# A change to a kernel

A Trainium2 kernel in Tile for eight cores. Each change is traced through the code before it is run; then its result is given, and at the end why.

## The kernel

This version passes the check below.

~~~python
import numpy as np
import ml_dtypes
import concourse.bass as bass
import concourse.tile as tile
from concourse import mybir
from concourse.masks import make_identity
BF = mybir.dt.bfloat16
F32 = mybir.dt.float32
ACT = mybir.ActivationFunctionType
ALU = mybir.AluOpType
AX = mybir.AxisListType
RG = [list(range(8))]
ALL = ("core_a", "core_b", "hbm")
NT = 8
E = 8
SL = 32
F = 176
EPS_LN = 1e-5
EPS_TOPK = 1e-20
BIG = 256.0
def input_shard_spec():
    return {
        "L0_attn_Wq": (None, ALL),
        "L0_attn_Wk": (None, ALL),
        "L0_attn_Wv": (None, ALL),
        "L0_attn_bq": (ALL,),
        "L0_attn_bk": (ALL,),
        "L0_attn_bv": (ALL,),
        "L0_ffn_w_gate_up": (ALL, None, None),
        "L0_ffn_w_down": (ALL, None, None),
    }
def _bf(a):
    return np.ascontiguousarray(a, dtype=np.float32).astype(ml_dtypes.bfloat16)
CB_LT, CB_ON = 0, 128
def _const_bf():
    lt = (np.arange(128)[:, None] < np.arange(128)[None, :]).astype(np.float32)
    ones = np.full((128, 128), 1.0 / 256.0)
    return _bf(np.concatenate([lt, ones], axis=1))
def _const_iota():
    v = np.repeat(np.arange(SL) - BIG, 4 * E)
    return _bf(np.broadcast_to(v[None, :], (128, SL * 4 * E)))
def _const_head():
    betas = np.linspace(np.log2(1.0 / 32.0), np.log2(1.0 / 512.0), 8)
    g = 1.0 - np.exp2(betas)
    i = np.arange(128)
    out = np.zeros((8, 128, 132), np.float64)
    for h in range(8):
        d = (i[None, :] - i[:, None]).astype(np.float64)
        out[h, :, 0:128] = np.where(d >= 0, (g[h] ** -(i + 1.0))[:, None], 0.0)
        out[h, :, 128] = g[h] ** (i + 1.0)
        for r in range(3):
            out[h, :, 129 + r] = g[h] ** (127.0 - i + 128.0 * r)
    return out.reshape(8 * 128, 132).astype(np.float32)
def bc(ap, dims):
    return bass.AP(ap.tensor, ap.offset, [list(ap.ap[0])] + [list(d) for d in dims])
def kernel(tc: tile.TileContext, ins: dict, outs: list) -> None:
    nc = tc.nc
    x = ins["L0_attn_x"][:].flatten_outer_dims()
    out = outs[0][:].flatten_outer_dims()
    cb_d = nc.inline_tensor(_const_bf(), name="cbf")
    ci_d = nc.inline_tensor(_const_iota(), name="ciota")
    ch_d = nc.inline_tensor(_const_head(), name="chead")
    ET = mybir.EngineType
    with tc.sbuf_pool(name="sb", bufs=1) as sb, tc.psum_pool(name="ps", bufs=1) as ps:
        def mm(name, shape=(128, 512), dt=F32):
            return ps.tile(list(shape), dt, name=name, tag="mm", bufs=8)
        gw = sb.tile([64, 256], BF, name="gw")
        xt = [sb.tile([128, 4, 256], BF, name=f"xt{i}") for i in range(2)]
        xT = [sb.tile([128, 2, 512], BF, name=f"xT{i}") for i in range(2)]
        cb = sb.tile([128, 256], BF, name="cb")
        ci = sb.tile([128, SL, 4 * E], BF, name="ci")
        ch = sb.tile([128, 132], F32, name="ch")
        xo = sb.tile([128, 2, 128], BF, name="xo")
        wqkv = sb.tile([128, 2, 3, 32], BF, name="wqkv")
        bqkv = sb.tile([128, 3, 32], BF, name="bqkv")
        wgu = sb.tile([128, 2, E * 2 * F], BF, name="wgu")
        wdA = sb.tile([128, 1, E * 256], BF, name="wdA")
        wdB = sb.tile([128, 1, E * 256], BF, name="wdB")
        wsg = sb.tile([128, 2, 704], BF, name="wsg")
        wsd = sb.tile([128, 3, 256], BF, name="wsd")
        wgu_d = ins["L0_ffn_w_gate_up"][:].rearrange("e f h -> (e f) h")
        wd_d = ins["L0_ffn_w_down"][:].rearrange("e h f -> (e h) f")
        def load_wgu(p):
            nc.sync.dma_start_transpose(out=wgu[:, :, p * 704:(p + 1) * 704], in_=wgu_d[p * 704:(p + 1) * 704, :])
        order = tc.manual_schedule(engines={ET.PE, ET.Activation, ET.DVE, ET.Pool, ET.SP})
        order.__enter__()
        pid_dve = nc.vector.partition_id()
        pid_pe = nc.tensor.partition_id()
        fill = sb.tile([128, 512], BF, name="fill")
        negm = sb.tile([128, 1], BF, name="negm")
        eps_t = sb.tile([128, 1], F32, name="eps_t")
        nc.gpsimd.memset(fill[:], 0.0)
        def load_x(i, eng):
            eng.dma_start(out=xt[i][:], in_=x[512 * i:512 * i + 512, :].rearrange("(t p) h -> p t h", p=128))
        load_x(0, nc.sync)
        nc.scalar.dma_start(out=gw[:], in_=ins["L0_ffn_gate_w"][:])
        nc.scalar.preload_act_table_set("natural_log_exp_and_others")
        load_x(1, nc.sync)
        ident = sb.tile([128, 128], BF, name="ident")
        make_identity(nc, ident[:])
        nc.gpsimd.memset(negm[:], -1.0 / 256.0)
        nc.gpsimd.memset(eps_t[:], EPS_LN)
        pid_act = nc.scalar.partition_id()
        nc.scalar.dma_start(out=ch[:], in_=ch_d[bass.ds(pid_act * 128, 128), :])
        nc.gpsimd.dma_start(out=cb[:], in_=cb_d[:])
        nc.gpsimd.dma_start(out=ci[:], in_=ci_d[:].rearrange("p (s c) -> p s c", s=SL))
        for j, nm in enumerate(("Wq", "Wk", "Wv")):
            nc.gpsimd.dma_start(out=wqkv[:, :, j, :],
                                in_=ins["L0_attn_" + nm][:].rearrange("(k p) d -> p k d", p=128))
        load_wgu(0)
        nc.sync.dma_start_transpose(out=wdA[:], in_=wd_d[:, 0:128])
        nc.sync.dma_start_transpose(out=wdB[:], in_=wd_d[:, 48:176])
        for j, nm in enumerate(("bq", "bk", "bv")):
            nc.sync.dma_start(out=bqkv[:, j, :], in_=ins["L0_attn_" + nm][:].partition_broadcast(128))
        for p in range(1, 4):
            load_wgu(p)
        nc.sync.dma_start_transpose(out=wsg[:], in_=ins["L0_ffn_ws_gate_up"][:])
        for c, f0 in enumerate((0, 128, 224)):
            nc.sync.dma_start_transpose(out=wsd[:, c:c + 1, :], in_=ins["L0_ffn_ws_down"][:, f0:f0 + 128])
        lt = cb[:, CB_LT:CB_LT + 128]
        ones = cb[:, CB_ON:CB_ON + 128]
        Sbd = sb.tile([128, 2, 4, 32], BF, name="Sbd")
        nc.gpsimd.memset(Sbd[:], 0.0)
        pid_pool = nc.gpsimd.partition_id()
        mnp = [mm(f"mnp{i}", (128, 4)) for i in range(2)]
        mn = sb.tile([128, NT], F32, name="mn")
        def dummy(*n):
            w = mm("warm")
            for c in n:
                nc.tensor.matmul(w[:, 0:c], lhsT=fill[:, 0:128], rhs=fill[:, 0:c], start=True, stop=True)
        def means(i):
            for t in range(4):
                for k in range(2):
                    nc.tensor.matmul(mnp[i][:, t:t + 1], lhsT=xT[i][:, k, 128 * t:128 * t + 128], rhs=negm[:],
                                     start=(k == 0), stop=(k == 1))
        gj = sb.tile([64, 256], BF, name="gj")
        gmv = sb.tile([64, 1], F32, name="gmv")
        ghl = sb.tile([64, 2, 256], BF, name="ghl")
        sh = sb.tile([128, NT], F32, name="sh")
        def shift(i):
            nc.vector.tensor_scalar(sh[:, 4 * i:4 * i + 4], xt[i][:, :, 0], -0.0625, None, op0=ALU.mult)
        shift(0)
        nc.vector.tensor_scalar(gj[:], gw[:], 1.0 / 256.0, None, op0=ALU.mult, op1=ALU.add, accum_out=gmv[:])
        nc.vector.tensor_scalar(ghl[:, 0, :], gw[:], gmv[:, 0:1], None, op0=ALU.subtract)
        nc.vector.scalar_tensor_tensor(ghl[:, 1, :], in0=gw[:], scalar=gmv[:, 0:1], in1=ghl[:, 0, :],
                                       op0=ALU.subtract, op1=ALU.subtract)
        def turn(i):
            for k in range(2):
                for t in range(4):
                    nc.tensor.transpose(xtp[i][k][:, t, :], xt_(4 * i + t)[:, 128 * k:128 * k + 128], ident[:])
        def xt_(t):
            return xt[t // 4][:, t % 4, :]
        xtp = [[mm(f"xtp{i}{k}", (128, 4, 128), BF) for k in range(2)] for i in range(2)]
        gtp = mm("gtp", (128, 2, 2, 64), BF)
        dummy(512, 512, 256)
        turn(0)
        for q in range(2):
            for k in range(2):
                nc.tensor.transpose(gtp[:, q, k, :], ghl[:, q, 128 * k:128 * k + 128], ident[0:64, 0:64])
        turn(1)
        gT = sb.tile([128, 2, 2, 64], BF, name="gT")
        s2 = sb.tile([128, NT], F32, name="s2")
        dm = sb.tile([128, NT], F32, name="dm")
        var = sb.tile([128, NT], F32, name="var")
        rstd = sb.tile([128, NT], F32, name="rstd")
        nmr = sb.tile([128, NT], F32, name="nmr")
        lv = sb.tile([128, NT], F32, name="lv")
        junk = sb.tile([128, 256], BF, name="junk")
        def square(t):
            nc.scalar.activation(junk[:], xt_(t), ACT.Square, bias=sh[:, t:t + 1], scale=0.0625,
                                 accum_out=s2[:, t:t + 1])
        def var_of(i):
            c = slice(4 * i, 4 * i + 4)
            nc.gpsimd.tensor_scalar(dm[:, c], sh[:, c], 16.0, 0.0, op0=ALU.mult, op1=ALU.add)
            nc.gpsimd.tensor_tensor(dm[:, c], dm[:, c], mn[:, c], op=ALU.subtract)
            nc.gpsimd.tensor_tensor(dm[:, c], dm[:, c], dm[:, c], op=ALU.mult)
        def var_end(i):
            c = slice(4 * i, 4 * i + 4)
            nc.gpsimd.tensor_tensor(var[:, c], s2[:, c], dm[:, c], op=ALU.subtract)
        def rstd_of(i):
            c = slice(4 * i, 4 * i + 4)
            nc.scalar.activation(lv[:, c], var[:, c], ACT.Ln, bias=eps_t[:])
            nc.scalar.activation(rstd[:, c], lv[:, c], ACT.Exp, scale=-0.5)
        lg = [mm(f"lg{i}", (128, 4, 64)) for i in range(2)]
        def logits(i):
            for t in range(4):
                for q in range(4):
                    nc.tensor.matmul(lg[i][:, t, :], lhsT=xT[i][:, q % 2, t * 128:(t + 1) * 128],
                                     rhs=gT[:, q // 2, q % 2, :], start=(q == 0), stop=(q == 3))
        dve, act = nc.vector.tensor_copy, nc.scalar.copy
        def turned(i):
            for k in range(2):
                dve(xT[i][:, k, :], xtp[i][k][:].rearrange("p t c -> p (t c)"))
        def take_means(i):
            act(mn[:, 4 * i:4 * i + 4], mnp[i][:])
        for t in range(4):
            square(t)
        turned(0)
        shift(1)
        dve(gT[:], gtp[:])
        turned(1)
        means(0)
        logits(0)
        means(1)
        logits(1)
        square(4)
        take_means(0)
        var_of(0)
        var_end(0)
        square(5)
        take_means(1)
        var_of(1)
        square(6)
        rstd_of(0)
        square(7)
        t8 = sb.tile([128, NT, 8], F32, name="t8")
        mask = sb.tile([128, NT, E], BF, name="mask")
        posm = sb.tile([128, NT * E], BF, name="posm")
        P = sb.tile([128, SL, NT, E], BF, name="P")
        xn = sb.tile([128, NT, 256], BF, name="xn")
        qp = [mm(f"qp{b}", (128, 4, 3, 32)) for b in range(2)]
        posp = [mm(f"posp{i}", (128, 32)) for i in range(2)]
        def top(i):
            for t in range(4):
                nc.vector.max(out=t8[:, 4 * i + t, :], in_=lg[i][:, t, :])
            nc.vector.tensor_tensor(mask[:, 4 * i:4 * i + 4, :], lg[i][:, :, bass.ds(pid_dve * 8, 8)],
                                    bc(t8[:, 4 * i, 5:6], [[8, 4], [0, E]]), op=ALU.is_ge)
        def half(i):
            return mask[:, 4 * i:4 * i + 4, :].rearrange("p t e -> p (t e)")
        def slot_mm(i):
            nc.tensor.matmul(posp[i][:], lhsT=lt, rhs=half(i), start=True, stop=True)
        def slot(i):
            nc.vector.scalar_tensor_tensor(posm[:, 32 * i:32 * i + 32], in0=half(i), scalar=-BIG, in1=posp[i][:],
                                           op0=ALU.mult, op1=ALU.add)
        def onehot(i):
            nc.vector.tensor_tensor(P[:, :, 4 * i:4 * i + 4, :].rearrange("p s t e -> p s (t e)"),
                                    ci[:], bc(posm[:, 32 * i:32 * i + 1], [[0, SL], [1, 32]]),
                                    op=ALU.is_equal)
        def qkv_mm(b):
            for n in range(4):
                for k in range(2):
                    nc.tensor.matmul(qp[b][:, n].rearrange("p j d -> p (j d)"),
                                     lhsT=xT[b][:, k, n * 128:(n + 1) * 128], rhs=wc[:, k, :],
                                     start=(k == 0), stop=(k == 1))
        def norm(t, eng):
            if eng is nc.scalar:
                eng.activation(xn[:, t, :], xt_(t), ACT.Identity, bias=nmr[:, t:t + 1], scale=rstd[:, t:t + 1])
            else:
                eng.tensor_scalar(xn[:, t, :], xt_(t), mn[:, t:t + 1], rstd[:, t:t + 1], op0=ALU.add, op1=ALU.mult)
        top(0)
        slot_mm(0)
        slot(0)
        onehot(0)
        arg = sb.tile([128, NT, 70], F32, name="arg")
        ex = sb.tile([128, NT, 70], F32, name="ex")
        xg = sb.tile([128, 2, E, NT, SL], BF, name="xg")
        def gather(t, engs):
            gp = mm(f"gp{t}", (128, 2, E, SL))
            for k in range(2):
                nc.tensor.matmul(gp[:, k], lhsT=xn[:, t, k * 128:(k + 1) * 128],
                                 rhs=P[:, :, t, :].rearrange("p s e -> p e s"), start=True, stop=True)
            if len(engs) == 1:
                engs[0](xg[:, :, :, t, :], gp[:])
            else:
                for k in range(2):
                    engs[k](xg[:, k, :, t, :], gp[:, k])
        top(1)
        for t in (0, 1):
            norm(t, nc.gpsimd)
        dummy(512, 512, 512)
        gather(0, (act,))
        var_end(1)
        rstd_of(1)
        gather(1, (act,))
        slot_mm(1)
        for t in (2, 3):
            norm(t, nc.gpsimd)
        slot(1)
        onehot(1)
        wpm = sb.tile([128, 96], F32, name="wpm")
        wc = sb.tile([128, 2, 96], BF, name="wc")
        wp_ = mm("wmean", (128, 96))
        for k in range(2):
            nc.tensor.matmul(wp_[:], lhsT=ones, rhs=wqkv[:, k].rearrange("p j d -> p (j d)"),
                             start=(k == 0), stop=(k == 1))
        gather(2, (act,))
        nc.scalar.copy(wpm[:], wp_[:])
        gather(3, (act,))
        for t in (5, 7):
            norm(t, nc.gpsimd)
        for t in (4, 6):
            norm(t, nc.vector)
        nc.gpsimd.tensor_tensor(wc[:], wqkv[:].rearrange("p k j d -> p k (j d)"), bc(wpm[:], [[0, 2], [1, 96]]),
                                op=ALU.subtract)
        for t in (4, 5, 6, 7):
            gather(t, (dve,) if t in (4, 6) else (act,))
        nc.gpsimd.tensor_tensor(arg[:, :, 64:70], t8[:, :, 0:6], bc(t8[:, :, 0:1], [[8, NT], [0, 6]]),
                                op=ALU.subtract)
        nc.gpsimd.tensor_tensor(arg[:, :, 64:70], arg[:, :, 64:70], bc(rstd[:], [[1, NT], [0, 6]]), op=ALU.mult)
        for i in range(2):
            nc.vector.tensor_tensor(arg[:, 4 * i:4 * i + 4, 0:64], lg[i][:],
                                    bc(t8[:, 4 * i, 0:1], [[8, 4], [0, 64]]), op=ALU.subtract)
        nc.gpsimd.tensor_tensor(arg[:, :, 0:64], arg[:, :, 0:64], bc(rstd[:], [[1, NT], [0, 64]]), op=ALU.mult)
        nc.scalar.activation(ex[:], arg[:], ACT.Exp)
        nc.scalar.preload_act_table_set("silu_and_others")
        for hf in range(2):
            nc.scalar.dma_start(out=xo[:, hf, :],
                                in_=x[bass.ds((pid_act // 2) * 128 + 512 * hf, 128), bass.ds((pid_act % 2) * 128, 128)])
        wdAv = wdA[:, 0, :].rearrange("p (e h) -> p e h", e=E)
        wdBv = wdB[:, 0, :].rearrange("p (e h) -> p e h", e=E)
        hs = {}
        spare = []
        def bank(name, shape, dt=F32):
            if not spare:
                return mm(name, shape, dt)
            b = spare.pop(0)
            spare.append(b)
            ap = b[:].bitcast(dt)[:, 0:int(np.prod(shape[1:]))]
            names = "abcd"[:len(shape) - 1]
            return ap.rearrange(f"p ({' '.join(names)}) -> p {' '.join(names)}",
                                **{c: d for c, d in zip(names, shape[1:])})
        def gate_up(p, src, n, tag):
            for part in range(3):
                gu = bank(f"gu{tag}{p}{part}", (128, 2, 256))
                n_ = 112 if part == 1 else 128
                for half in range(2):
                    for k in range(2):
                        st_, sp_ = k == 0, k == 1
                        fo = half * F
                        if part < 2:
                            e = 2 * p + part
                            c0 = e * 352 + fo + (48 if part == 0 else 0)
                            nc.tensor.matmul(gu[0:n_, half, 0:n], lhsT=wgu[:, k, c0:c0 + n_], rhs=src(k, e),
                                             start=st_, stop=sp_)
                        else:
                            for q in range(2):
                                e = 2 * p + q
                                c0 = e * 352 + fo + (0 if q == 0 else 112)
                                nc.tensor.matmul(gu[64 * q:64 * q + 64, half, 0:n], lhsT=wgu[:, k, c0:c0 + 64],
                                                 rhs=src(k, e), start=st_, stop=sp_)
                hs[tag, p, part] = glu(gu[0:n_, 0, 0:n], gu[0:n_, 1, 0:n], n_, n, f"{tag}{p}{part}", tag[0])
        def glu(g, u, n_, n, nm, ring="m"):
            sg = sb.tile([128, 256], BF, name=f"sg{nm}", tag="sg" + ring, bufs=12)
            hh = sb.tile([128, 256], BF, name=f"hh{nm}", tag="hh" + ring, bufs=15)
            nc.scalar.activation(sg[0:n_, 0:n], g, ACT.Silu)
            nc.vector.tensor_tensor(hh[0:n_, 0:n], sg[0:n_, 0:n], u, op=ALU.mult)
            return hh
        def down(p, dst, n, tag, engs):
            yp = [bank(f"yp{tag}{2 * p + q}", (128, 2, 256)) for q in range(2)]
            halves = [(h, slice(h * 128, h * 128 + 128)) for h in range(n // 128)]
            for h, cs in halves:
                for q in range(2):
                    r = slice(64 * q, 64 * q + 64)
                    nc.tensor.matmul(yp[q][:, h, :], lhsT=hs[tag, p, 2][r, cs],
                                     rhs=(wdAv, wdBv)[q][r, 2 * p + q, :], start=(h == 0), stop=False,
                                     skip_group_check=True)
            for q in range(2):
                kk = 128 if q == 0 else 112
                for h, cs in halves:
                    nc.tensor.matmul(yp[q][:, h, :], lhsT=hs[tag, p, q][0:kk, cs],
                                     rhs=(wdBv, wdAv)[q][0:kk, 2 * p + q, :], start=False, stop=(h == n // 128 - 1),
                                     skip_group_check=True)
                engs[q](dst(2 * p + q), yp[q][:, 0:n // 128, :] if n > 128 else yp[q][:, 0, :])
        y = sb.tile([128, E, 2, 256], BF, name="y")
        def main_src(k, e):
            return xg[:, k, e].rearrange("p t s -> p (t s)")
        def main_dst(e):
            return y[:, e]
        xno = sb.tile([128, 2, 256], BF, name="xno")
        xoT = sb.tile([128, 2, 2, 128], BF, name="xoT")
        hsh = []
        def shared_t():
            xp = mm("xp", (128, 2, 2, 128), BF)
            for hf in range(2):
                for k in range(2):
                    nc.tensor.transpose(xp[:, k, hf, :], xno[:, hf, 128 * k:128 * k + 128], ident[:])
            nc.scalar.copy(xoT[:], xp[:])
        def shared_gate_up_mm(c):
            f0 = (0, 128, 224)[c]
            gu = mm(f"sgu{c}", (128, 2, 256))
            for half in range(2):
                for k in range(2):
                    c0 = 352 * half + f0
                    nc.tensor.matmul(gu[:, half, :], lhsT=wsg[:, k, c0:c0 + 128],
                                     rhs=xoT[:, k].rearrange("p a t -> p (a t)"), start=(k == 0), stop=(k == 1))
            return gu
        def shared_glu(c, gu):
            hsh.append(glu(gu[:, 0, :], gu[:, 1, :], 128, 256, f"s{c}"))
        qkv = sb.tile([128, 3, NT, 32], BF, name="qkv")
        qs = sb.tile([128, NT, 32], BF, name="qs")
        ksc = sb.tile([128, 3, NT, 32], BF, name="ksc")
        kqT = sb.tile([128, 4, 128], BF, name="kqT")
        sm = sb.tile([128, 2, 4, 128], BF, name="sm")
        ao = sb.tile([128, 8, 2, 32], BF, name="ao")
        def attn_qkv(b):
            for n in range(4):
                nc.vector.scalar_tensor_tensor(qkv[:, :, 4 * b + n, :], in0=qp[b][:, n],
                                               scalar=rstd[:, 4 * b + n:4 * b + n + 1], in1=bqkv[:],
                                               op0=ALU.mult, op1=ALU.add)
        def attn_prep():
            nc.gpsimd.tensor_scalar(qs[:], qkv[:, 0], ch[:, 128:129], 0.0, op0=ALU.mult, op1=ALU.add)
            for r_ in range(3):
                nc.gpsimd.tensor_scalar(ksc[:, r_], qkv[:, 1], ch[:, 129 + r_:130 + r_], 0.0,
                                        op0=ALU.mult, op1=ALU.add)
        def attn_transposes():
            tp = mm("tp", (128, 4, 128), BF)
            for b in range(2):
                nc.tensor.transpose(tp[:, b, :], qkv[:, 1, 4 * b:4 * b + 4, :].rearrange("p n d -> p (n d)"), ident[:])
            for b in range(2):
                nc.tensor.transpose(tp[:, 2 + b, :], qs[:, 4 * b:4 * b + 4, :].rearrange("p n d -> p (n d)"), ident[:])
            nc.scalar.copy(kqT[:], tp[:])
            Sp = mm("Sp", (128, 2, 32))
            for b in range(2):
                for n in range(1, 4):
                    for m in range(n):
                        nc.tensor.matmul(Sp[32 * n:32 * n + 32, b, :], lhsT=ksc[:, n - 1 - m, 4 * b + m, :],
                                         rhs=qkv[:, 2, 4 * b + m, :], start=(m == 0), stop=(m == n - 1))
            for n in range(1, 4):
                r = slice(32 * n, 32 * n + 32)
                nc.scalar.copy(Sbd[r, :, n, :], Sp[r, :, :])
        def attn_scores():
            scp = [mm(f"scp{n}", (128, 2, 128)) for n in range(4)]
            for b in range(2):
                for n in range(4):
                    r = slice(32 * n, 32 * n + 32)
                    nc.tensor.matmul(scp[n][:, b, :], lhsT=kqT[r, b, :], rhs=kqT[r, 2 + b, :], start=True, stop=True)
            for n in range(4):
                nc.vector.tensor_tensor(sm[:, :, n, :], scp[n][:], bc(ch[:, 0:128], [[0, 2], [1, 128]]), op=ALU.mult)
        def attn_out():
            ap = mm("ap", (128, 2, 4, 32))
            for b in range(2):
                nc.tensor.matmul(ap[:, b], lhsT=kqT[:, 2 + b, :], rhs=Sbd[:, b], start=(b == 0), stop=False,
                                 skip_group_check=True)
            for b in range(2):
                for n in range(4):
                    nc.tensor.matmul(ap[:, b, n, :], lhsT=sm[:, b, n, :], rhs=qkv[:, 2, 4 * b + n, :],
                                     start=False, stop=(b == 1 and n == 3), skip_group_check=True)
            for c in range(2):
                nc.scalar.copy(bc(ao[:, c, 0, 0:1], [[128, 4], [32, 2], [1, 32]]),
                               ap[:].rearrange("p b n d -> p n b d"))
        zs = sb.tile([128, NT], F32, name="zs")
        e6 = sb.tile([128, NT], F32, name="e6")
        rden = sb.tile([128, NT], F32, name="rden")
        cw = sb.tile([128, NT, E], F32, name="cw")
        comb = sb.tile([128, NT, E], BF, name="comb")
        Pw = sb.tile([128, 2, E, 4, SL], BF, name="Pw")
        S = sb.tile([128, 2, E, 128], BF, name="S")
        def combine():
            nc.vector.reduce_sum(zs[:], ex[:, :, 0:64], axis=AX.X)
            nc.vector.reduce_sum(e6[:], ex[:, :, 64:70], axis=AX.X)
            nc.vector.scalar_tensor_tensor(rden[:], in0=zs[:], scalar=EPS_TOPK, in1=e6[:], op0=ALU.mult, op1=ALU.add)
            nc.vector.reciprocal(rden[:], rden[:])
            nc.vector.reduce_max(mxf[:], cnt[:], axis=AX.X)
            nc.vector.tensor_scalar(mxi[:], mxf[:], 256.0, None, op0=ALU.mult)
            attn_prep()
            nc.gpsimd.tensor_tensor(cw[:], ex[:, :, bass.ds(pid_pool * 8, 8)], mask[:], op=ALU.mult)
            nc.gpsimd.tensor_tensor(comb[:], cw[:], bc(rden[:], [[1, NT], [0, E]]), op=ALU.mult)
        def own_rows():
            for hf in range(2):
                nc.gpsimd.tensor_copy(xno[:, hf, :],
                                      xn[:, bass.ds(pid_pool // 2 + 4 * hf, 1), :].rearrange("p o h -> p (o h)"))
        def weigh(hf, eng):
            eng.tensor_tensor(Pw[:, hf], P[:, :, 4 * hf:4 * hf + 4, :].rearrange("p s t e -> p e t s"),
                              bc(comb[:, 4 * hf, 0:1], [[1, E], [E, 4], [0, SL]]), op=ALU.mult)
            nc.sync.dma_start_transpose(out=S[:, hf], in_=Pw[:, hf].rearrange("p e t s -> p (e t s)"))
        def zero_rows():
            for e in range(0, E, 2):
                nc.gpsimd.memset(wdBv[0:16, e, :], 0.0)
        mxf = sb.tile([128, 1], F32, name="mxf")
        mxi = sb.tile([128, 1], mybir.dt.int32, name="mxi")
        cnt = mm("cnt", (128, 64))
        qkv_mm(0)
        qkv_mm(1)
        nc.tensor.matmul(cnt[:], lhsT=ones, rhs=mask[:].rearrange("p t e -> p (t e)"), start=True, stop=True)
        zero_rows()
        attn_qkv(0)
        attn_qkv(1)
        combine()
        gate_up(0, main_src, 256, "m")
        weigh(1, nc.gpsimd)
        gate_up(1, main_src, 256, "m")
        weigh(0, nc.vector)
        own_rows()
        nc.gpsimd.memset(wsd[0:32, 2, :], 0.0)
        gate_up(2, main_src, 256, "m")
        down(0, main_dst, 256, "m", (act, act))
        attn_transposes()
        gate_up(3, main_src, 256, "m")
        down(1, main_dst, 256, "m", (act, dve))
        attn_scores()
        shared_t()
        down(2, main_dst, 256, "m", (act, dve))
        attn_out()
        shared_glu(0, shared_gate_up_mm(0))
        down(3, main_dst, 256, "m", (dve, act))
        pb = sb.tile([128, NT, 256], BF, name="pb")
        def scatter(hf):
            op = [mm(f"op{hf}{g}", (128, 256)) for g in range(4)]
            for e in range(E):
                for g in range(4):
                    r = slice(32 * g, 32 * g + 32)
                    nc.tensor.matmul(op[g][:], lhsT=S[r, hf, e, :], rhs=y[r, e, hf, :],
                                     start=(e == 0), stop=(e == E - 1))
            return op
        def evacuate(hf, op):
            for g in range(4):
                (act if g % 2 else dve)(pb[:, 4 * hf + g, :], op[g][:])
        posf = sb.tile([128, 4 * E], F32, name="posf")
        P2 = sb.tile([128, SL, 4, E], BF, name="P2")
        Pw2 = sb.tile([128, E, 4, SL], BF, name="Pw2")
        S2 = sb.tile([128, E, 128], BF, name="S2")
        xg2 = sb.tile([128, 2, E, 4, SL], BF, name="xg2")
        y2 = sb.tile([128, E, 256], BF, name="y2")
        def extra_round(hf, n):
            nc.vector.tensor_scalar(posf[:], posm[:, 32 * hf:32 * hf + 32], float(-SL * n), None, op0=ALU.add)
            nc.vector.tensor_tensor(P2[:].rearrange("p s t e -> p s (t e)"), ci[:],
                                    bc(posf[:, 0:1], [[0, SL], [1, 32]]), op=ALU.is_equal)
            for t in range(4):
                gp = bank(f"gx{hf}{n}{t}", (128, 2, E, SL))
                for k in range(2):
                    nc.tensor.matmul(gp[:, k], lhsT=xn[:, 4 * hf + t, k * 128:(k + 1) * 128],
                                     rhs=P2[:, :, t, :].rearrange("p s e -> p e s"), start=True, stop=True)
                act(xg2[:, :, :, t, :], gp)
            nc.vector.tensor_tensor(Pw2[:], P2[:].rearrange("p s t e -> p e t s"),
                                    bc(comb[:, 4 * hf, 0:1], [[1, E], [E, 4], [0, SL]]), op=ALU.mult)
            for q in range(2):
                sp = bank(f"sx{hf}{n}{q}", (128, 4, 128), BF)
                for e in range(4):
                    nc.tensor.transpose(sp[:, e, :], Pw2[:, 4 * q + e].rearrange("p t s -> p (t s)"), ident[:])
                dve(S2[:, 4 * q:4 * q + 4, :], sp)
            for p in range(4):
                tag = f"x{hf}{n}"
                gate_up(p, lambda k, e: xg2[:, k, e].rearrange("p t s -> p (t s)"), 128, tag)
                down(p, lambda e: y2[:, e, :], 128, tag, (act, dve))
            for g in range(4):
                r = slice(32 * g, 32 * g + 32)
                ox = bank(f"ox{hf}{n}{g}", (128, 256))
                for e in range(E):
                    nc.tensor.matmul(ox, lhsT=S2[r, e, :], rhs=y2[r, e, :], start=(e == 0), stop=(e == E - 1))
                nc.vector.tensor_tensor(pb[:, 4 * hf + g, :], pb[:, 4 * hf + g, :], ox, op=ALU.add)
        def extra(hf):
            with tc.If(mx > SL):
                for n in range(1, 128 // SL):
                    extra_round(hf, n)
        ra = sb.tile([128, 8, 2, 32], BF, name="ra")
        rp = [sb.tile([128, 8, 128], BF, name=f"rp{hf}") for hf in range(2)]
        fo_ = [sb.tile([128, 128], BF, name=f"fo{hf}") for hf in range(2)]
        fa = [sb.tile([128, 8, 128], BF, name=f"fa{hf}") for hf in range(2)]
        def fin_a(hf):
            fin = mm(f"fin{hf}", (128, 128))
            nc.tensor.matmul(fin[:], lhsT=ident[:], rhs=xo[:, hf, :], start=True, stop=False)
            nc.tensor.matmul(fin[:], lhsT=ident[:], rhs=ra[:, bass.ds((pid_pe % 2) * 4, 4), hf, :], start=False, stop=False)
            return fin
        def fin_b(hf):
            for r in range(8):
                nc.tensor.matmul(fin[hf][:], lhsT=ident[:], rhs=rp[hf][:, r, :], start=False, stop=(hf == 1 and r == 7))
        def fin_c(hf):
            for c in range(3):
                nc.tensor.matmul(fin[hf][:], lhsT=hsh[c][:, 128 * hf:128 * hf + 128],
                                 rhs=wsd[:, c, bass.ds((pid_pe % 2) * 128, 128)], start=False, stop=(hf == 0 and c == 2))
        with tc.collective(replica_groups=RG, shared_outs=[ra[:], rp[0][:], rp[1][:], fa[0][:], fa[1][:]],
                           sems=5) as cc:
            s1, s2, s3, s4, s5 = cc.sems
            i1 = cc.remote_dma_broadcast_einops(ra[:].rearrange("p r a d -> p r (a d)"),
                                                ao[:].rearrange("p r a d -> p r (a d)"), remote_sem=s1,
                                                rearrange="R p S f -> S p R f")
            op = scatter(0)
            evacuate(0, op)
            op = scatter(1)
            spare += [mm(f"spare{i}") for i in range(2)]
            sgu = [shared_gate_up_mm(c) for c in (1, 2)]
            mx = nc.values_load(mxi[0:1, 0:1], engines=[ET.PE, ET.Activation, ET.DVE], min_val=0, max_val=128)
            i2 = []
            for hf in range(2):
                if hf == 1:
                    evacuate(1, op)
                extra(hf)
                i2.append(cc.remote_dma_broadcast_einops(
                    rp[hf][:], pb[:, 4 * hf:4 * hf + 4, :].rearrange("p t (q f) -> p (t q) f", q=2),
                    remote_sem=(s2, s3)[hf], rearrange="R p S f -> S p R f"))
            for c in (1, 2):
                shared_glu(c, sgu[c - 1])
            cc.wait_inc(s1, i1, acquire=[ra[:]])
            fin = [fin_a(hf) for hf in range(2)]
            i3 = []
            for hf in range(2):
                cc.wait_inc((s2, s3)[hf], i2[hf], acquire=[rp[hf][:]])
                fin_b(hf)
                if hf == 0:
                    fin_c(0)
                    fin_c(1)
                nc.vector.tensor_copy(fo_[hf][:], fin[hf][:])
                i3.append(cc.remote_dma_broadcast_einops(fa[hf][:], fo_[hf][:], remote_sem=(s4, s5)[hf],
                                                         repeat="R p f -> S p R f"))
            for hf in range(2):
                cc.wait_inc((s4, s5)[hf], i3[hf], acquire=[fa[hf][:]])
                nc.sync.dma_start(out=out[512 * hf:512 * hf + 512, :].rearrange("(t p) f -> p t f", p=128),
                                  in_=fa[hf][:].rearrange("p (t q) f -> p t (q f)", q=2))
        order.__exit__(None, None, None)
~~~

## The check

Each version is built for the chip and then run in the instruction-level simulator with its race detector on. The run must end, and the outputs must be finite and agree with the reference within bounds. A version can fail by a data race, a semaphore race, a deadlock, NaN or inf, wrong values, a read of memory that it has not written, or a refusal by the build. The simulator fills memory that was never written with NaN and refuses most reads of bytes that still belong to an earlier tile. Tile gives a tile its slot at its first write; tiles of one tag take their slots in the order in which the code first writes them, while other ready work may be reordered; a deadlock over slots is found when the kernel is built.

## Change 1, to the kernel above

~~~diff
--- before.py
+++ after.py
@@ -451,7 +451,8 @@
             nc.vector.scalar_tensor_tensor(rden[:], in0=zs[:], scalar=EPS_TOPK, in1=e6[:], op0=ALU.mult, op1=ALU.add)
             nc.vector.reciprocal(rden[:], rden[:])
             nc.vector.reduce_max(mxf[:], cnt[:], axis=AX.X)
-            nc.vector.tensor_scalar(mxi[:], mxf[:], 256.0, None, op0=ALU.mult)
+            nc.vector.tensor_scalar(nxc[:], thr[:], mxf[:, 0:1], None, op0=ALU.is_lt, op1=ALU.add, accum_out=nxf[:])
+            nc.vector.tensor_copy(nxi[:], nxf[:])
             attn_prep()
             nc.gpsimd.tensor_tensor(cw[:], ex[:, :, bass.ds(pid_pool * 8, 8)], mask[:], op=ALU.mult)
             nc.gpsimd.tensor_tensor(comb[:], cw[:], bc(rden[:], [[1, NT], [0, E]]), op=ALU.mult)
@@ -467,7 +468,10 @@
             for e in range(0, E, 2):
                 nc.gpsimd.memset(wdBv[0:16, e, :], 0.0)
         mxf = sb.tile([128, 1], F32, name="mxf")
-        mxi = sb.tile([128, 1], mybir.dt.int32, name="mxi")
+        thr = sb.tile([128, 128 // SL - 1], F32, name="thr")
+        nxc = sb.tile([128, 128 // SL - 1], F32, name="nxc")
+        nxf = sb.tile([128, 1], F32, name="nxf")
+        nxi = sb.tile([128, 1], mybir.dt.int32, name="nxi")
         cnt = mm("cnt", (128, 64))
         qkv_mm(0)
         qkv_mm(1)
@@ -480,6 +484,8 @@
         weigh(1, nc.gpsimd)
         gate_up(1, main_src, 256, "m")
         weigh(0, nc.vector)
+        for r in range(1, 128 // SL):
+            nc.gpsimd.memset(thr[:, r - 1:r], SL * r / 256.0)
         own_rows()
         nc.gpsimd.memset(wsd[0:32, 2, :], 0.0)
         gate_up(2, main_src, 256, "m")
@@ -512,7 +518,7 @@
         xg2 = sb.tile([128, 2, E, 4, SL], BF, name="xg2")
         y2 = sb.tile([128, E, 256], BF, name="y2")
         def extra_round(hf, n):
-            nc.vector.tensor_scalar(posf[:], posm[:, 32 * hf:32 * hf + 32], float(-SL * n), None, op0=ALU.add)
+            nc.vector.tensor_scalar(posf[:], posf[:], float(-SL), None, op0=ALU.add)
             nc.vector.tensor_tensor(P2[:].rearrange("p s t e -> p s (t e)"), ci[:],
                                     bc(posf[:, 0:1], [[0, SL], [1, 32]]), op=ALU.is_equal)
             for t in range(4):
@@ -539,9 +545,9 @@
                     nc.tensor.matmul(ox, lhsT=S2[r, e, :], rhs=y2[r, e, :], start=(e == 0), stop=(e == E - 1))
                 nc.vector.tensor_tensor(pb[:, 4 * hf + g, :], pb[:, 4 * hf + g, :], ox, op=ALU.add)
         def extra(hf):
-            with tc.If(mx > SL):
-                for n in range(1, 128 // SL):
-                    extra_round(hf, n)
+            nc.vector.tensor_copy(posf[:], posm[:, 32 * hf:32 * hf + 32])
+            with tc.For_i(0, nx):
+                extra_round(hf, 1)
         ra = sb.tile([128, 8, 2, 32], BF, name="ra")
         rp = [sb.tile([128, 8, 128], BF, name=f"rp{hf}") for hf in range(2)]
         fo_ = [sb.tile([128, 128], BF, name=f"fo{hf}") for hf in range(2)]
@@ -569,7 +575,7 @@
             op = scatter(1)
             spare += [mm(f"spare{i}") for i in range(2)]
             sgu = [shared_gate_up_mm(c) for c in (1, 2)]
-            mx = nc.values_load(mxi[0:1, 0:1], engines=[ET.PE, ET.Activation, ET.DVE], min_val=0, max_val=128)
+            nx = nc.values_load(nxi[0:1, 0:1], min_val=0, max_val=128 // SL - 1)
             i2 = []
             for hf in range(2):
                 if hf == 1:
~~~

### Trace

1. Hunks in order.
 - `combine()`: the int32 write to `mxi` goes. In its place come a Vector compare of `thr[:]` with `mxf[:, 0:1]`, accumulated into `nxf`, and a copy to `nxi`.
 - Declarations: `thr` and `nxc` are [128, 3] fp32, `nxf` is [128, 1] fp32, `nxi` is [128, 1] int32.
 - After `weigh(0, nc.vector)`: three Pool memsets of `thr[:, r - 1:r]`.
 - `extra_round`: `posf` is updated in place by -32.
 - `extra`: `tc.If(mx > SL)` around three rounds becomes a copy into `posf` and `tc.For_i(0, nx)` around one round.
 - `values_load`: reads `nxi` on the default engines, maximum 3.

2. Arithmetic of the count. `cnt` is `ones` (1/256) times `mask` summed over 128 partitions, so each of its 64 columns is count/256, exact in fp32. `mxf` is the largest. The intended thresholds are 32/256, 64/256 and 96/256, which are 0.125, 0.25 and 0.375. With a maximum count of 32, 0.125 < 0.125 is false and there are 0 rounds, which is right because positions run 0 to 31. With 33, one threshold is passed and one round covers slots 32 to 63. With 128, all three pass. The formula is sound provided `thr` holds those numbers.

3. Operand rules for the compare. Input `thr` is in SBUF, the scalar is a [128, 1] fp32 pointer, the output is fp32 [128, 3], and the accumulator output uses `op1=ALU.add` with no second scalar. That is the form already used for `gj` with `accum_out=gmv[:]`. All operands start at partition 0. `nxf` becomes a small integer from 0 to 3 and `tensor_copy` casts it to int32 exactly. The operands are legal.

4. Who writes `thr` before that compare? Walk the top-level calls as the code issues them: `cnt = mm(...)`, `qkv_mm(0)`, `qkv_mm(1)`, the `cnt` matmul, `zero_rows()`, `attn_qkv(0)`, `attn_qkv(1)`, `combine()`, `gate_up(0, ...)`, `weigh(1, nc.gpsimd)`, `gate_up(1, ...)`, `weigh(0, nc.vector)`, and only then
 `for r in range(1, 128 // SL): nc.gpsimd.memset(thr[:, r - 1:r], SL * r / 256.0)`.
 `combine()` is a function, but its call stands ahead of `gate_up(0, ...)`, so its line `nc.vector.tensor_scalar(nxc[:], thr[:], mxf[:, 0:1], ...)` is traced before all three memsets. No other line names `thr` as an output. The first access to `thr` in traced order is therefore a read.

5. Could a schedule run the memsets first anyway? Dependencies follow the traced order: the compare has no earlier writer to depend on, while each memset overwrites bytes that the compare reads and so must come after it. In addition, `order = tc.manual_schedule(...)` covers Pool and DVE. On Pool the memsets sit behind `weigh(1, nc.gpsimd)`, which needs `comb`, and `comb` needs `rden` from Vector in the same `combine()`. The read precedes the write on every order that the dependencies allow. The three columns that the compare streams have never been written on any core.

6. What does that read meet? `thr` gets its slot at its first write, and at the compare it has had none. Either the builder objects to a tile read before a write, or the simulator reads bytes that hold its NaN fill. Taken purely as numbers, NaN < mxf would be false, `nxf` would be 0, and the loops would run zero trips. That would leave the outputs plain when no count exceeds 32. The check however counts a read of unwritten memory as a failure in itself, and this happens ahead of any output. A false compare also means that no NaN would travel on into `nxf`.

7. The loop-carried `posf`. The copy gives `posm`; trip 1 subtracts 32, trip 2 gives -64, trip 3 gives -96. These match the old `-SL * n` for n = 1, 2, 3. `posf` is fp32 and `posm` values are integers from -256 to 127, exact in bf16. The in-place Vector update reads and writes the same elements. The values hold.

8. Pools inside the loop. One trip takes four `gate_up` calls of three parts, which is 12 `hh` tiles in tag `hhx` (15 slots) and 12 in `sgx` (12 slots). For both halves that is 24 tiles, where the old form traced 72. PSUM in the loop comes from `bank`, which alternates two `spare` tiles and takes no new slot. `spare` holds 2, `sgu` 2 and `op` of `scatter(1)` 4, which is 8 banks. Half 0 had been evacuated before `scatter(1)`. No slot cycle appears.

9. Do the spare banks survive a back edge? A trip takes 4 gather banks, 2 transpose banks, 4 × (3 + 2) = 20 and 4 output banks, 30 in all. The default back edge is a full drain and barrier, so trip 2's first matmul into a spare comes after trip 1's last Vector read. The two groups of `sgu` stay in their own banks.

10. The loop on all engines. `values_load` now has no engine list, so Pool and SP hold `nx` as well, which a loop with an all-engine back edge needs. All engines of a core read the same `nxi[0:1, 0:1]`. Cores may take different trip counts, but the body holds no remote operation; each half's broadcast of `pb` stands after its own `extra(hf)`. Semaphores reset at the back edge against collective semaphores raised by peers: the deciding code is not printed. Whether `For_i` takes its step by default is likewise not printed.

11. Weighing. The count formula, the `posf` stepping and the banks all close. What remains open is the builder's treatment of `For_i(0, nx)` inside a collective. The certain fault is the order of `thr`: the compare in `combine()` reads three columns whose memsets come two `gate_up` calls later, on every schedule. It is met long before either loop runs. The forecast is a read of never-written memory, with a builder refusal as the lesser possibility.

Verdict before the run: it reads memory that it has not written, or goes out of bounds (chance of passing: 3 in 100).

### Result

The version read memory that it had not written, or went out of bounds.

~~~text
concourse.bass_interp.WorkerFailure: Worker process crashed during simulation: 1 (exit code 1), 2 (exit code 1), 3 (exit code 1), 4 (exit code 1), 5 (exit code 1), 6 (exit code 1), 7 (exit code 1), 8 (exit code 1)
Worker 1 raised RuntimeError: Attempt to read data for sbuf tensor thr_393 (id: 66) accessed memory that's uninitialized
(The other workers' errors are in this exception's `raised`, and on stderr.)
~~~

## Trying a fix

Trace steps 4 to 6 found this fault. The message's `thr_393` is the [128, 3] tile `thr`. Its compare in `combine()` runs before all three memsets, and the simulator stopped workers 1 to 8 there with "uninitialized". A repair must put the memsets ahead of the `combine()` call.

~~~diff
--- before.py
+++ after.py
@@ -473,4 +473,6 @@
         nxf = sb.tile([128, 1], F32, name="nxf")
         nxi = sb.tile([128, 1], mybir.dt.int32, name="nxi")
+        for r in range(1, 128 // SL):
+            nc.gpsimd.memset(thr[:, r - 1:r], SL * r / 256.0)
         cnt = mm("cnt", (128, 64))
         qkv_mm(0)
@@ -485,6 +487,4 @@
         gate_up(1, main_src, 256, "m")
         weigh(0, nc.vector)
-        for r in range(1, 128 // SL):
-            nc.gpsimd.memset(thr[:, r - 1:r], SL * r / 256.0)
         own_rows()
         nc.gpsimd.memset(wsd[0:32, 2, :], 0.0)
~~~

The three memsets now precede the compare, which therefore waits for 0.125, 0.25 and 0.375. They need no input, so Pool cannot block on Vector there, and no tile or bank is added. The build had already accepted `tc.For_i(0, nx)` without a step. The risk left is what the first fault hid: the loops' semaphore resets beside the remote broadcasts, a race across a back edge, or a wrong trip count. A pass is likelier than not. Chance of passing: 77 in 100.

The patched version passed the check.

The run confirms that filling `thr` ahead of `combine()` passes the check; the patched version was not run on a chip. The patch cures the fault, keeps the whole change, and adds only the Pool-to-Vector dependence that the compare needs. "stopped workers 1 to 8 there" says too much: the printed error text is worker 1's only. "A repair must put the memsets ahead of the `combine()` call" is too strict as well: memsets inside `combine()`, issued ahead of the compare, would also give the read its writes. No printed line shows whether any trip of the loops ran.

## Why change 1 failed

The check's own rule decides: a Vector read of SBUF bytes that nothing has written fails. A dependence orders a read behind writes traced before it, and a write traced later comes behind the read. Before the change the count line took 256.0 as an immediate and needed no filled tile.

The version was not run on a chip. By the code a chip would compare against leftover SBUF bytes, so `nx` could be anything from 0 to 3. A surplus trip adds zeros; a missing one drops tokens.

The trace in hindsight. Step 4 decided it, by walking the calls rather than the definitions, and step 5 closed the escape through scheduling.

Step 6 is right that no write comes before the compare, but false where "at the compare it has had none" is taken to mean that the tile has no slot: the simulator reached a read of the named SBUF tensor, so the program was built and the tile had a place. That also settles its either-or, since the simulator objected and not the builder.

The recounts hold: thresholds 0.125, 0.25 and 0.375; 24 `hh` tiles against 72; 2 + 2 + 4 banks; 4 + 2 + 20 + 4 = 30 calls of `bank`.

Step 10 left two doubts on unprinted lines, the default step of `For_i` and its semaphore resets inside the collective. The patched version keeps that loop and passed, so the build accepts the missing step and the check found no fault with the resets. How many trips the inputs called for is not shown, so the pass does not prove that a back edge with its resets was ever taken.

To carry over. When a change adds a constant tile that is read inside a helper function, find the helper's call, not its definition, and check that the fill is issued before the read that this call issues, either ahead of the call or inside the helper ahead of the read.
